# A change to a kernel

A Trainium2 kernel in raw Bass. Each change is traced through the code before it is run; then its result is given, and at the end why.

## The inputs

From the reference program:

~~~python
kernel_name = 'mk_seq_preln_d1_jaxref_r4_13ca23'
~~~

The reference program's inputs, by name, type and shape:

~~~text
L0_attn_x: float32 [8, 512, 256]
L0_attn_wq: float32 [256, 256]
L0_attn_wk: float32 [256, 256]
L0_attn_wv: float32 [256, 256]
L0_attn_wo: float32 [256, 256]
L0_attn_wg1: float32 [256, 128]
L0_attn_wg2: float32 [128, 256]
L0_attn_norm_w: float32 [256]
L0_ffn_centroids: float32 [8, 256]
L0_ffn_ln_g: float32 [8, 256]
L0_ffn_ln_b: float32 [8, 256]
L0_ffn_w1: float32 [8, 1024, 256]
L0_ffn_b1: float32 [8, 1024]
L0_ffn_w2: float32 [8, 256, 1024]
L0_ffn_b2: float32 [8, 256]
~~~

## The kernel

This version passes the check below. Parts that the changes do not touch are left out, as marked.

~~~python
from contextlib import ExitStack
from collections import namedtuple
import numpy as np
import concourse.bass as bass
from concourse import mybir
ALU = mybir.AluOpType
ACT = mybir.ActivationFunctionType
F32 = mybir.dt.float32
BF16 = mybir.dt.bfloat16
F32R = mybir.dt.float32r
I32 = mybir.dt.int32
U8 = mybir.dt.uint8
AX_X = mybir.AxisListType.X
P = 128
EPS = 1e-5
Step = namedtuple("Step", "half par of")
def before(s, n):
    v = s.par - n
    return Step(s.half + v // s.of, v % s.of, s.of)
def number(s):
    return s.half * s.of + s.par
def need(eng, sem, per, s, k):
    base = per * s.par + k + 1
    if not isinstance(s.half, int):
        eng.wait_ge(sem, s.half * (s.of * per) + base)
    elif s.of * per * s.half + base > 1:
        eng.wait_ge(sem, s.of * per * s.half + base)
def start_at_one(eng, sems):
    for s in sems:
        eng.sem_inc(s, 1)
def build_program(nc, x, wq, wk, wv, wo, wg1, wg2, norm_w, centroids_t, ln_g, ln_b, w1_t, b1, w2_t, b2, out):
    NSEQ, T, D = x.shape
# ... lines 33 to 35 left out
    TJ = T // P
    DC = D // P
    H = D // P
    NCH = H * TJ
    FC = F // P
    N = NSEQ * T
# ... lines 42 to 44 left out
    LEVELS = 7
    MASKED = 5
    HALF = P // 2
# ... lines 48 to 56 left out
    assert EARLY * T > E * (P - 1) + (NA - 1) * P
    assert D == 2 * P and T == 4 * P and G1 == P and NSEQ % 2 == 0 and E == 8
    rows = nc.dram_tensor("rows_by_expert", (E * REGION, RW), I32, kind="Internal").ap()
    ctx = ExitStack()
    with ctx:
        def sb(name, shape, dt):
            return ctx.enter_context(nc.sbuf_tensor(name, shape, dt))
        def sem(name):
            return ctx.enter_context(nc.semaphore(name))
        w2_sb = sb("w2_sb", [P, E * FC * D], F32)
        PHASE1_AB = 24576
        ARENA = 33808
        arena_at = -(-nc.sbuf_base // 32) * 32
        arena = sb("arena", [P, ARENA], F32)
        assert nc.sbuf_base == arena_at + 4 * ARENA
        class Layout:
            def __init__(self, at, end):
                self.at, self.end = at, end
            def take(self, n):
                self.at += n
                assert self.at <= self.end, (self.at, self.end)
                return arena[:, self.at - n:self.at]
            def take_rounded(self, name, n):
                self.take(n)
                return nc.alloc_sbuf_tensor_at(name, [P, n], F32R, offset=arena_at + 4 * (self.at - n))[:, :]
        lay = Layout(0, PHASE1_AB)
        x_sb = [lay.take(TJ * D) for _ in range(2)]
# ... lines 84 to 90 stand in the diff
            kq[i] = lay.take(2 * H * T)
            decay[i] = lay.take(2 * H * T)
            v_sb[i] = lay.take(TJ * D)
            gate[i] = lay.take(TJ * D)
            attn_t[i] = lay.take(NCH * P)
        take_of(0)
        wq_sb = lay.take(DC * D)
        wk_sb = lay.take(DC * D)
        wv_sb = lay.take(DC * D)
        wg1_sb = lay.take(DC * G1)
        wg2_sb = lay.take(D)
        dead_at = lay.at
        take_of(1)
        k_tok = lay.take((TJ - 1) * D)
        state = lay.take((TJ - 1) * D)
        lay = Layout(PHASE1_AB, ARENA)
        o_sb = lay.take(TJ * D)
# ... lines 108 to 114 stand in the diff
        mask_f = x1[:, 0:LEVELS * 2 * HALF]
        lay3 = Layout(0, dead_at)
        w1_now = [lay3.take(DC * F) for _ in range(SLOTS)]
        gathered = [lay3.take(RW + 2)[:, 0:RW] for _ in range(SLOTS)]
        h_sb = lay3.take(F)
        h_act = lay3.take(F)
        h_at = lay3.at - F
        lay3.at = dead_at - F
        h_low = lay3.take_rounded("h_low", F)
        h_high = nc.alloc_sbuf_tensor_at("h_high", [P, F], F32R, offset=arena_at + 4 * h_at)[:, :]
        lay4 = Layout(dead_at, PHASE1_AB)
        w2_high = [lay4.take_rounded(f"w2_high{i}", FC * D) for i in range(2)]
        w2_low = [lay4.take_rounded(f"w2_low{i}", FC * D) for i in range(2)]
# ... lines 128 to 141 left out
        ge_f = lay2.take(TS * E)
        by_ge = lay2.take(TS * E)
        per_tile = lay2.take(7 * TS)
        k_mix = [sb(f"k_mix{i}", [P, PAIRS * P], F32)[:, :] for i in range(2)]
        b2_sb = arena[:, h_at + F:h_at + F + E * D]
# ... lines 147 to 152 stand in the diff
        xl_t = [over_masks[:, i * DC * P:(i + 1) * DC * P] for i in range(2)]
        y_sb = over_masks[:, 2 * DC * P:2 * DC * P + D]
        norm_col = sb("norm_col", [P, DC], F32)
        cent_sb = sb("cent_sb", [P, DC * E], F32)
        g_col = sb("g_col", [P, E * DC], F32)
        b_col = sb("b_col", [P, E * DC], F32)
        b1_col = sb("b1_col", [P, E * FC], F32)
        aff = sb("aff", [P, TJ * E], F32)
        iota_e = sb("iota_e", [P, E], F32)
        iota_t = sb("iota_t", [P, TS], F32)
        iota_p = sb("iota_p", [P, 1], F32)
        minus_half = sb("minus_half", [P, 2 * TJ], F32)
        tile_expert = sb("tile_expert", [P, TS], I32)
        take_idx = sb("take_idx", [P, TS], I32)
        put_of = sb("put_of", [P, TS], I32)
        skip = sb("skip", [P, TS], F32)
        aff_best = sb("aff_best", [P, TJ], F32)
        stat = {n: sb(f"{n}_stat", [P, TJ, 6], F32) for n in "xou"}
        mom = {n: sb(f"{n}_mom", [P, TJ, 2], F32) for n in "xou"}
        var_eps = {n: sb(f"{n}_vareps", [P, (2 if n == "u" else 1) * TJ], F32) for n in "xou"}
        rstd = {n: sb(f"{n}_rstd", [P, (2 if n == "u" else 1) * TJ], F32) for n in "xou"}
        shift = {n: sb(f"{n}_shift", [P, (2 if n == "u" else 1) * TJ], F32) for n in "xou"}
        neg_mean = {n: sb(f"{n}_neg_mean", [P, TJ], F32) for n in "xou"}
        base_scale = sb("base_scale", [P, TJ], F32)
        bank_a = [ctx.enter_context(nc.psum_tensor(f"bank_a{i}", [P, 512], F32)) for i in range(2)]
# ... lines 178 to 190 left out
        s_const = sem("constants_ready")
# ... lines 192 to 194 left out
        s_stat = {n: sem(f"{n}_stats") for n in "xou"}
        s_mom = {n: sem(f"{n}_moments") for n in "xou"}
# ... lines 197 to 203 left out
        s_xn = sem("xn_ready")
        s_tp = sem("xn_transposed")
        s_xnt = sem("xnt_ready")
        s_kz = sem("kz_done")
        s_k = sem("k_ready")
        s_f = sem("f_ready")
        s_f0 = sem("decay0_ready")
        s_qz = sem("qz_done")
        s_qs = sem("q_sigmoid_ready")
        s_q = sem("q_ready")
        s_g1z = sem("g1z_done")
        s_g1 = sem("g1_ready")
        s_vz = sem("vz_done")
        s_v = sem("v_ready")
        s_gz = sem("gatez_done")
        s_gate = sem("gate_ready")
# ... lines 220 to 225 stand in the diff
        s_up = sem("level_update")
        s_mix = sem("keys_mixed")
        s_pick = sem("level_picked")
        s_wide = sem("wide_levels_picked")
        s_k7 = sem("k_transposed")
        s_kt = sem("k_tok_ready")
        s_kv = sem("kv_done")
        s_state = sem("state_ready")
        s_o = sem("o_done")
        s_og = sem("o_gated")
        s_on = sem("on_ready")
        s_ot = sem("on_transposed")
        s_ont = sem("ont_ready")
# ... lines 239 to 241 left out
        s_x1t = sem("x1t_ready")
        s_affz = sem("aff_done")
        s_best = sem("best_ready")
        s_aff = sem("aff_ready")
        s_alpha = sem("alpha_ready")
        s_base = sem("base_ready")
        s_zn = sem("zn_ready")
# ... lines 249 to 258 left out
        s_xl = sem("xl_ready")
        s_h = sem("h_done")
        s_hb = sem("h_biased")
        s_hr = sem("h_ready")
# ... lines 263 to 272 left out
        def tree(buf, l):
            n = H * T
            at = 0 if l == 0 else 2 * n - (2 * n >> l)
            return buf[:, at:at + (n >> l)]
        def factor(buf, h, l, second):
            n = P >> (l + 1)
            return strided(tree(buf, l), h * TJ * 2 * n + 1 - second, [2 * n, TJ], [2, n], [0, 2 ** l])
        def strided(base, at, *dims):
            return bass.AP(base.tensor, base.offset + at, [list(base.ap[0]), *[list(d) for d in dims]])
        K_EVEN, Q_EVEN, Q_ODD, K_ODD = 0, P, 2 * P, 3 * P
        PAIR = 4 * P
# ... lines 284 to 288 left out
        def chunk(buf, h, c, which):
            at = (h * TJ // 2 + c // 2) * PAIR + which[c % 2]
            return buf[:, at:at + P]
# ... lines 292 to 330 left out
        def pipeline(eng, step):
            def at(i):
# ... lines 333 to 335 left out
            for i in range(NSEQ + 1):
                at(i)
# ... lines 338 to 353 left out
        def _(sp):
# ... lines 355 to 364 left out
            for e in range(E):
                w = slice(e * FC * D, (e + 1) * FC * D)
                sp.dma_start(w2_sb[:, w], w2_t[:, w]).then_inc(s_w2, 16)
            def step(a, b, c, nxt):
                ahead = before(nxt, -1) if nxt is not None else None
                if ahead is not None and number(ahead) < NSEQ:
                    need_apart(sp, s_xn, TJ, a, TJ)
                    sp.dma_start(tiles(x_sb[ahead.par]), seq_rows(x_t, ahead)).then_inc(s_x[ahead.par], 16)
# ... lines 373 to 375 left out
                if a is None:
                    need(sp, s_o, 2, c, 2)
                    need(sp, s_og, 2, c, 2)
                    need(sp, s_state, 5, c, 5)
                    need(sp, s_dz, H, b, H)
                    need(sp, s_q0, 1, b, 1)
                    for n in range(SLOTS):
                        fetch_w1(tile(n))
            def fetch_w1(t):
                p = t.par
# ... lines 386 to 396 left out
        def _(pool):
            start_at_one(pool, [*s_ve.values(), *s_neg.values(), *s_rstd.values(), *s_shift.values(), s_sloti, s_tree, s_qk, s_q0, s_bscale])
# ... lines 399 to 408 left out
            own(pool.memset(ones[:, :], 1.0))
# ... lines 410 to 422 left out
            pool.sem_inc(s_const, 1)
            def make_masks():
                pool.memset(mask_f, 1.0).then_inc(s_setup, 1)
                for side in range(2):
                    pool.wait_ge(s_setup, made + 1 + side * 2 * LEVELS)
                    for l in range(LEVELS):
                        h = 2 ** l
                        for odd in range(2):
                            at = (2 * l + odd) * HALF
                            view = mask_f[:, at:at + HALF].rearrange("p (n h) -> p n h", h=h)
# ... lines 433 to 437 left out
                pool.wait_ge(s_setup, made + 1 + 4 * LEVELS)
                pool.sem_inc(s_mask, 1)
            def norm(n, s):
                need_apart(pool, s_mom[n], TJ, s, TJ)
                pool.tensor_scalar(neg_mean[n][:, :], mom[n][:, :, 0], -1.0, None, ALU.mult).then_inc(s_neg[n], 1)
# ... lines 443 to 447 left out
                pool.tensor_tensor(shift[n][:, :], neg_mean[n][:, :], rstd[n][:, :], ALU.mult).then_inc(s_shift[n], 1)
            def double_norm(s):
                need_apart(pool, s_mom["u"], TJ, s, TJ)
                pool.tensor_scalar(neg_mean["u"][:, :], mom["u"][:, :, 0], -1.0, None, ALU.mult).then_inc(s_neg["u"], 1)
                pool.tensor_scalar(var_eps["u"][:, 0:TJ], mom["u"][:, :, 1], EPS, None, ALU.add).then_inc(s_ve["u"], 1)
                pool.tensor_scalar(var_eps["u"][:, TJ:2 * TJ], mom["u"][:, :, 1], 1.0 + EPS, EPS * EPS, ALU.mult,
# ... lines 454 to 458 left out
                pool.tensor_tensor(shift["u"][:, :].rearrange("p (two j) -> p two j", two=2),
                                   neg_mean["u"][:, :].unsqueeze(1).broadcast_to([P, 2, TJ]),
                                   rstd["u"][:, :].rearrange("p (two j) -> p two j", two=2), ALU.mult).then_inc(s_shift["u"], 1)
                pool.tensor_scalar(base_scale[:, :], rstd["u"][:, 0:TJ], 1.0, None, ALU.add).then_inc(s_bscale, 1)
            def scatter_rows(c):
# ... lines 464 to 467 left out
                need_apart(pool, s_zn, TJ, c, TJ)
                need_apart(pool, s_base, TJ, c, TJ)
                need_apart(pool, s_alpha, 1, c, 1)
# ... lines 471 to 474 left out
            def step(a, b, c, nxt):
                if c is not None and b is not None:
                    need(pool, s_on, TJ, c, 0)
                    norm("o", c)
                if c is not None and number(c) > 0:
                    scatter_rows(before(c, 1))
                if a is None:
                    pool.wait_ge(s_idx, 2)
                    need(pool, s_o, 2, c, 2)
                    need(pool, s_state, 5, c, 5)
# ... lines 485 to 491 stand in the diff
                    for l in range(1, LEVELS + 1):
                        if l > 1:
# ... lines 494 to 499 stand in the diff
                    pool.tensor_tensor(split_chunks(qk), split_chunks(q_raw), keys(kq[a.par]), ALU.mult).then_inc(s_qk, 1)
                if c is not None:
                    need(pool, s_zn, TJ, c, 0)
                    need(pool, s_base, TJ, c, 0)
                    need(pool, s_aff, 1, c, 0)
                    double_norm(c)
                if a is None:
                    need(pool, s_on, TJ, b, 0)
                    norm("o", b)
                if nxt is not None:
                    need(pool, s_xn, TJ, nxt, 0)
# ... lines 511 to 518 stand in the diff
                pool.indirect_dma_start(out=gathered[p].bitcast(I32), out_offset=None, in_=rows,
                                        in_offset=bass.IndirectOffsetOnAxis(ap=take_idx[:, n:n + 1], axis=0)).then_inc(s_rows[p], 16)
            def target(n):
                p = n % SLOTS
                pool.wait_ge(s_rows[p], 16 * (n // SLOTS) + 16)
                pool.tensor_scalar(put_of[:, n:n + 1], gathered[p][:, 2 * D + 1:2 * D + 2], skip[:, n:n + 1], None, ALU.add).then_inc(s_put, 1)
# ... lines 525 to 545 left out
                turn(n)
            pool.wait_ge(s_row_out[1], 16 * TJ * (NSEQ - EARLY))
            pool.wait_ge(s_idx, 5)
            for n in range(NA - SLOTS, TILES):
                turn(n)
            for p in range(SLOTS):
# ... lines 552 to 558 stand in the diff
            def copy(dst, src):
                return act.activation(dst, src, ACT.Copy)
            def mix(b, l, h):
                need(act, s_lev, H * LEVELS, b, H * (l - 1) + h + 1 if l > 0 else 0)
                if l == 0:
                    need(act, s_k, H, b, h + 1)
                for odd in range(2):
                    if l > 0:
                        need(act, s_up, 2 * H * LEVELS, b, 2 * (H * (l - 1) + h) + odd + 1)
                    copy(mixed_to(k_mix[l % 2], h, l, odd), mixed_from(kq[b.par], h, l, odd)).then_inc(s_mix, 1)
            def wide_pick(b, l):
                h = 2 ** l
                need(act, s_lev, H * LEVELS, b, H * l + H)
                if l == MASKED:
                    need(act, s_at0, H, b, H)
                for odd in range(2):
                    for n in range(HALF // h):
                        p0 = (2 * n + odd) * h
                        scores = bank_l[l % 2][p0:p0 + h, :].rearrange("p (m two s) -> p m two s", m=PAIRS, two=2)[:, :, odd, n * h:(n + 1) * h]
                        copy(strided(attn_t[b.par][p0:p0 + h, :], (P if odd else h) + n * 2 * h, [2 * P, PAIRS], [1, h]), scores).then_inc(s_wide, 1)
# ... lines 579 to 581 left out
            def x_norm(a):
                need(act, s_shift["x"], 1, a, 1)
                need(act, s_tp, DC, a, 0)
                for j in range(TJ):
                    normed("x", tiles(xn)[:, j], x_sb[a.par], a, j, s_xn)
            def xn_copy(a, i):
# ... lines 588 to 590 left out
                copy(xn_t[:, i * T:(i + 1) * T], bank_a[i][:, :]).then_inc(s_xnt, 1)
            def k_sigmoid(a, h):
# ... lines 593 to 595 left out
                act.activation(keys(kq[a.par], h), split_chunks(bank_a[h][:, :]), ACT.Sigmoid).then_inc(s_k, 1)
            def one_minus_k(a, h):
                if h == 0:
                    need(act, s_up, 2 * H * LEVELS, before(a, 2), 2 * H * LEVELS)
                need(act, s_k, H, a, h + 1)
                act.activation(split_chunks(tree(decay[a.par], 0)[:, h * T:(h + 1) * T]), keys(kq[a.par], h), ACT.Copy,
                               bias=1.0, scale=-1.0).then_inc(s_f, 1)
            def q_sigmoid(a, h):
                need(act, s_qz, H, a, h + 1)
                if h == 0:
                    need(act, s_qk, 1, a, 0)
                    need(act, s_q0, 1, a, 0)
                act.activation(q_raw[:, h * T:(h + 1) * T], bank_a[h][:, :], ACT.Sigmoid).then_inc(s_qs, 1)
            def o_norm(c, j):
                need(act, s_shift["o"], 1, c, 1)
                normed("o", tiles(o_sb)[:, j], o_sb, c, j, s_on)
            def o_copy(c, i):
# ... lines 613 to 618 stand in the diff
                copy(g1_t, bank_a[0][:, :]).then_inc(s_g1, 1)
            def k_tok_copies(b):
                need(act, s_k7, 1, b, 1)
                need(act, s_kv, 2, b, 0)
                copy(k_tok[:, 0:512], bank_b[0][:, :]).then_inc(s_kt, 1)
                copy(k_tok[:, 512:768], bank_b[1][:, 0:256]).then_inc(s_kt, 1)
            def x1_copies(c):
                need(act, s_affz, 1, c, 0)
                for i in range(DC):
                    need(act, s_t2, DC, c, i + 1)
                    copy(x1_t[:, i * T:(i + 1) * T], bank_c[i][:, :]).then_inc(s_x1t, 1)
            def v_copy(a, i):
                if i == 0:
                    need(act, s_o, 2, before(a, 2), 2)
                need(act, s_vz, 2, a, i + 1)
                copy(v_sb[a.par][:, i * 512:(i + 1) * 512], bank_a[1 - i][:, :]).then_inc(s_v, 1)
            def gate_sigmoid(a, i):
                if i == 0:
# ... lines 637 to 642 stand in the diff
                n = number(c)
                copy(tiles(row_sb, RW)[:, :, 2 * D + 1], ids[:, n * TJ:(n + 1) * TJ]).then_inc(s_alpha, 1)
            def rows_of(c):
                need(act, s_shift["u"], 1, c, 1)
                need(act, s_bscale, 1, c, 1)
                n = number(c)
                if n > 0:
                    act.wait_ge(s_row_out[n > EARLY], 16 * TJ * (n - EARLY if n > EARLY else n))
                for j in range(TJ):
                    act.activation(tiles(row_sb, RW)[:, j, 0:D], tiles(x1)[:, j], ACT.Identity,
                                   bias=shift["u"][:, TJ + j:TJ + j + 1],
                                   scale=rstd["u"][:, TJ + j:TJ + j + 1]).then_inc(s_zn, 1)
                    act.activation(tiles(row_sb, RW)[:, j, D:2 * D], tiles(x1)[:, j], ACT.Identity,
                                   bias=shift["u"][:, j:j + 1], scale=base_scale[:, j:j + 1]).then_inc(s_base, 1)
            def step(a, b, c, nxt):
                def of(s, f, *args):
                    if s is not None:
                        f(s, *args)
# ... lines 661 to 684 left out
                    for h in range(H):
                        of(b, mix, l, h)
                of(b, wide_pick, 5)
                of(a, q_sigmoid, 1)
                of(b, wide_pick, 6)
# ... lines 690 to 702 stand in the diff
                if isinstance(t.half, int):
                    act.wait_ge(s_idx, 1 if number(t) < NA else 3)
                e = act.value_load(expert_of(t), min_val=0, max_val=E - 1)
                need(act, s_zt, 1, t, 1)
                need(act, s_h, 2, before(t, 2), 2)
                for i in range(DC):
                    act.activation(xl_t[t.par % 2][:, i * P:(i + 1) * P], bank_b[0][:, i * P:(i + 1) * P], ACT.Identity,
                                   bias=b_col[:, bass.ds(e * DC + i, 1)], scale=g_col[:, bass.ds(e * DC + i, 1)]).then_inc(s_xl, 1)
            def relu(t):
                need(act, s_ye, 1, t, 0)
                for i in range(2):
                    need(act, s_hb, 2, t, i + 1)
                    w = slice(i * F // 2, (i + 1) * F // 2)
                    act.activation((h_high if in_parts(t) else h_act)[:, w], h_sb[:, w], ACT.Relu).then_inc(s_hr, 1)
            def high_part(t):
                e = act.value_load(expert_of(t), min_val=0, max_val=E - 1)
                if isinstance(t.half, int) and number(t) in (NA, NA + 1):
                    need(act, s_o, 2, LAST_SEQ, 2)
                    need(act, s_og, 2, LAST_SEQ, 2)
                need(act, s_ye, 1, before(t, 2), 1)
                copy(w2_high[t.par % 2], w2_of(e)).then_inc(s_whi, 1)
            def turn(t):
                relu(t)
                if exists(before(t, -1)) and in_parts(before(t, -1)):
                    high_part(before(t, -1))
# ... lines 728 to 733 stand in the diff
            need(act, s_pick, 2 * MASKED, LAST_SEQ, 2 * MASKED)
            gains(tile(0))
            gains(tile(1))
            for j in range(TJ):
                o_norm(LAST_SEQ, j)
# ... lines 739 to 753 left out
        def _(pe):
            start_at_one(pe, [s_tp, s_kz, s_qz, s_g1z, s_vz, s_gz, s_dz, s_lev, s_k7, s_kv, s_o, s_ot, s_y, s_t2, s_affz, s_rank, s_zt, s_h, s_ye])
            def level(b, l, h):
                buf = kq[b.par]
                if l == 0:
                    need(pe, s_q0, 1, b, 1)
                need(pe, s_mix, 2 * H * LEVELS, b, 2 * (H * l + h + 1))
                if l <= MASKED + 1:
                    need(pe, s_pick, 2 * MASKED, b, 2 * max(l - 1, 0))
# ... lines 763 to 766 left out
            def transposes(a, i):
                need(pe, s_xn, TJ, a, TJ)
                need(pe, s_at0, H, a, 0)
                for j in range(TJ):
                    m = pe.transpose(bank_a[i][:, j * P:(j + 1) * P], tiles(xn)[:, j, i * P:(i + 1) * P], ident[:, :])
                m.then_inc(s_tp, 1)
            def channels(w, width, h, bank, i):
                return pe.matmul(bank[:, :], w[:, i * width + h * P:i * width + (h + 1) * P], xn_t[:, i * T:(i + 1) * T],
                                 start=(i == 0), stop=(i == DC - 1))
            def k_proj(a, h, i):
                need(pe, s_xnt, DC, a, max(h, i) + 1)
                m = channels(wk_sb, D, h, bank_a[h], i)
                if i == DC - 1:
                    m.then_inc(s_kz, 1)
            def q_proj(a, h, i):
                need(pe, s_k, H, a, h + 1)
                m = channels(wq_sb, D, h, bank_a[h], i)
                if i == DC - 1:
                    m.then_inc(s_qz, 1)
            def g1_proj(a, i):
                need(pe, s_q, H, a, 1)
                m = channels(wg1_sb, G1, 0, bank_a[0], i)
                if i == DC - 1:
                    m.then_inc(s_g1z, 1)
            def v_proj(a, half):
                if half == 0:
                    need(pe, s_q, H, a, 2)
                else:
                    need(pe, s_g1, 1, a, 1)
                for j in range(2):
                    for i in range(DC):
                        t0 = i * T + (2 * half + j) * P
                        m = pe.matmul(bank_a[1 - half][:, j * D:(j + 1) * D], xn_t[:, t0:t0 + P], wv_sb[:, i * D:(i + 1) * D],
                                      start=(i == 0), stop=(i == DC - 1))
                m.then_inc(s_vz, 1)
            def gate_proj(a, half):
                need(pe, s_g1, 1, a, 1)
                need(pe, s_v, 2, a, half + 1)
                for j in range(2):
                    t0 = (2 * half + j) * P
# ... lines 807 to 815 stand in the diff
                for c in range(TJ - 1):
                    for h in range(H):
                        n = c * H + h
                        m = pe.transpose(bank_b[n // 4][:, n % 4 * P:(n % 4 + 1) * P],
                                         chunk(kq[b.par], h, c, KEY), ident[:, :])
                m.then_inc(s_k7, 1)
            def key_values(b):
                need(pe, s_v, 2, b, 2)
                for c in range(TJ - 1):
                    for h in range(H):
                        n = c * H + h
                        if n % 4 == 0:
                            need(pe, s_kt, 2, b, n // 4 + 1)
                        if n == 4:
                            m.then_inc(s_kv, 1)
                        m = pe.matmul(bank_b[n // 4][:, n % 4 * P:(n % 4 + 1) * P], k_tok[:, n * P:(n + 1) * P],
                                      v_sb[b.par][:, n * P:(n + 1) * P], start=True, stop=True)
                m.then_inc(s_kv, 1)
            def outputs(b, half, between=None):
                need(pe, s_pick, 2 * MASKED, b, 2 * MASKED)
                need(pe, s_wide, 6, b, 6)
                need(pe, s_state, 5, b, 5)
                for c in (2 * half, 2 * half + 1):
                    for h in range(H):
                        dst = bank_b[half][:, c % 2 * D + h * P:c % 2 * D + (h + 1) * P]
                        t0 = h * T + c * P
                        if c > 0:
                            n = (c - 1) * H + h
                            pe.matmul(dst, chunk(kq[b.par], h, c, QUERY), state[:, n * P:(n + 1) * P], start=True, stop=False)
                        m = pe.matmul(dst, attn_t[b.par][:, t0:t0 + P], v_sb[b.par][:, c * D + h * P:c * D + (h + 1) * P],
# ... lines 846 to 851 left out
            def o_transposes(c, i):
                if i == 0:
                    need(pe, s_aff, 1, c, 0)
                else:
                    need(pe, s_x1t, DC, c, 0)
                    need(pe, s_slot, 2, c, 0)
                for j in range(TJ):
                    need(pe, s_on, TJ, c, TJ if i else j + 1)
                    m = pe.transpose(bank_c[i][:, j * P:(j + 1) * P], tiles(o_sb)[:, j, i * P:(i + 1) * P], ident[:, :])
                m.then_inc(s_ot, 1)
            def out_proj(c, half, j):
                need(pe, s_ont, DC, c, DC)
                for i in range(DC):
                    t0 = i * T + (2 * half + j) * P
                    m = pe.matmul(bank_c[half][:, j * D:(j + 1) * D], o_t[:, t0:t0 + P], wo_sb[:, i * D:(i + 1) * D],
# ... lines 867 to 875 left out
            def affinity(c, n):
                j, i = n // DC, n % DC
                if n == 0:
                    need(pe, s_x1t, DC, c, DC)
                m = pe.matmul(bank_c[0][:, j * E:(j + 1) * E], x1_t[:, i * T + j * P:i * T + (j + 1) * P],
                              cent_sb[:, i * E:(i + 1) * E], start=(i == 0), stop=(i == DC - 1))
                if n == DC * TJ - 1:
                    m.then_inc(s_affz, 1)
            def ranks(c):
                need(pe, s_route, 6, c, 6)
                need(pe, s_x1t, DC, c, DC)
                if number(c) in (EARLY - 1, NSEQ - 1):
                    pe.matmul(bank_c[1][:, E * TJ:E * (TJ + 1)], ones[:, :], upto5[:, :, TJ], start=True, stop=True).then_inc(s_total, 1)
                pe.matmul(bank_c[1][:, 0:E * TJ], earlier, hot5[:, :, 1:TJ + 1], start=True, stop=False)
                pe.matmul(bank_c[1][:, 0:E * TJ], ones[:, :], upto5[:, :, 0:TJ], start=False, stop=True).then_inc(s_rank, 1)
            def step(a, b, c, nxt):
                def of(s, f, *args):
                    if s is not None:
                        f(s, *args)
                if b is not None and isinstance(b.half, int) and number(b) == 0:
                    pe.wait_ge(s_wo, DC)
                    pe.wait_ge(s_small, 64)
                    for i in range(DC):
                        m = pe.matmul(bank_c[0][:, 0:E], ones[:, :], cent_sb[:, i * E:(i + 1) * E], start=(i == 0), stop=(i == DC - 1))
# ... lines 900 to 955 left out
            def z_transposes(t):
                p = t.par
                pe.wait_ge(s_rows[p], t.half * 16 + 16)
                need(pe, s_xl, DC, t, 0)
# ... lines 960 to 962 left out
            def up(t):
                need(pe, s_xl, DC, t, DC)
                pe.wait_ge(s_w1[t.par], t.half * 16 + 16)
                for k in range(FC):
                    if k % 4 == 0:
                        need(pe, s_hb, 2, before(t, 1), k // 4 + 1)
                    for i in range(DC):
                        m = pe.matmul(bank_a[k // 4][:, k % 4 * P:(k % 4 + 1) * P], w1_now[t.par][:, i * F + k * P:i * F + (k + 1) * P],
                                      xl_t[t.par % 2][:, i * P:(i + 1) * P], start=(i == 0), stop=(i == DC - 1))
                    if k % 4 == 3:
                        m.then_inc(s_h, 1)
            def down(t):
                p = t.par % 2
# ... lines 976 to 979 left out
                for k in range(FC):
                    if k % 4 == 0:
                        need(pe, s_hr, 2, t, k // 4 + 1)
# ... lines 983 to 985 left out
            def down_in_parts(t):
                p = t.par % 2
# ... lines 988 to 990 left out
                for k in range(FC):
                    if k % 4 == 0:
                        need(pe, s_hr, 2, t, k // 4 + 1)
                    h, w = slice(k * P, (k + 1) * P), slice(k * D, (k + 1) * D)
# ... lines 995 to 1002 left out
            def turn(t):
                if exists(before(t, -1)):
                    up(before(t, -1))
                if exists(before(t, -2)):
                    z_transposes(before(t, -2))
                if in_parts(t):
                    down_in_parts(t)
# ... lines 1010 to 1015 stand in the diff
            need(pe, s_og, 2, c, 2)
            z_transposes(tile(0))
            z_transposes(tile(1))
            ranks(LAST_BUT_ONE)
            need(pe, s_at0, H, c, H)
# ... lines 1021 to 1024 left out
            need(pe, s_pick, 2 * MASKED, c, 2 * MASKED)
            need(pe, s_wide, 6, c, 6)
# ... lines 1027 to 1033 left out
            for n in range(DC * TJ):
                affinity(c, n)
            turn(tile(3))
            ranks(c)
            for n in range(4, NA):
                turn(tile(n))
# ... lines 1040 to 1046 stand in the diff
                    dve.bn_stats(stat[n][:, j, :], tiles(src)[:, j]).then_inc(s_stat[n], 1)
            def moments(n, s):
                need(dve, s_shift[n], 1, s, 0)
                for j in range(TJ):
                    need_apart(dve, s_stat[n], TJ, s, j + 1)
                    dve.bn_aggr(mom[n][:, j, :], stat[n][:, j, :]).then_inc(s_mom[n], 1)
# ... lines 1053 to 1055 left out
            def x_stats(a):
                dve.wait_ge(s_x[a.par], a.half * 16 + 16)
                need(dve, s_mom["x"], TJ, a, 0)
                stats("x", x_sb[a.par], a)
            def update(b, l, h):
                need(dve, s_lev, H * LEVELS, b, H * l + h + 1)
                if l > 0:
                    need(dve, s_tree, LEVELS, b, l)
                    need(dve, s_up, 2 * H * LEVELS, b, 2 * (H * (l - 1) + h + 1))
                for second in range(2):
                    half = updated(kq[b.par], h, l, second)
                    dve.tensor_tensor(half, half, factor(decay[b.par], h, l, second), ALU.mult).then_inc(s_up, 1)
            def pick(b, l):
                if l == 0:
                    need_apart(dve, s_at0, H, b, H)
                else:
                    need_apart(dve, s_pick, 2 * MASKED, b, 2 * l)
                for odd in range(2):
                    m0 = (2 * l + odd) * PAIRS * HALF
# ... lines 1075 to 1080 stand in the diff
                dve.tensor_tensor(attn_t[a.par][:, h * T:(h + 1) * T].rearrange("p (n t) -> p n t", t=P),
                                  bank_a[1 - h][:, :].rearrange("p (n t) -> p n t", t=P),
                                  ident[:, :].unsqueeze(1).broadcast_to([P, TJ, P]), ALU.mult).then_inc(s_at0, 1)
            def affinities(c):
                need(dve, s_rstd["u"], 1, c, 1)
                need(dve, s_affz, 1, c, 1)
                dve.tensor_tensor(by_e(aff[:, :]), by_e(bank_c[0][:, 0:TJ * E]),
                                  rstd["u"][:, 0:TJ].unsqueeze(2).broadcast_to([P, TJ, E]), ALU.mult).then_inc(s_aff, 1)
                need(dve, s_aff, 1, c, 1)
                need(dve, s_alpha, 1, c, 0)
                dve.tensor_reduce(aff_best[:, :], by_e(aff[:, :]), AX_X, ALU.max).then_inc(s_best, 1)
            def route(c):
# ... lines 1093 to 1099 left out
                dve.scalar_tensor_tensor(out=by_e(is_max), in0=by_e(is_max), scalar=-float(E), in1=over_j(iota_e[:, :]),
                                         op0=ALU.mult, op1=ALU.add).then_inc(s_route, 1)
# ... lines 1102 to 1110 left out
                dve.tensor_tensor_scan(out=upto, data0=carry, data1=hot, initial=0.0, op0=ALU.mult, op1=ALU.add).then_inc(s_route, 1)
# ... lines 1112 to 1124 left out
            def tile_counts(region, more):
                own(dve.tensor_tensor(n_e, end_e, region, ALU.subtract))
# ... lines 1127 to 1129 left out
                own(dve.tensor_tensor_scan(out=t_upto, data0=ones[:, 0:E], data1=nt_e, initial=0.0, op0=ALU.mult, op1=ALU.add))
# ... lines 1131 to 1137 left out
            def tile_rows(region, n):
                number_1, sum_at, row = column_of(0, n), column_of(2, n), column_of(4, n)
                own(dve.tensor_tensor(at_e, nt_e, t_upto, ALU.subtract))
                own(dve.scalar_tensor_tensor(out=at_e, in0=at_e, scalar=float(P), in1=region, op0=ALU.mult, op1=ALU.add))
                own(dve.tensor_tensor(d_at[:, 0:E - 1], at_e[:, 1:E], at_e[:, 0:E - 1], ALU.subtract))
                own(dve.tensor_scalar(row_at[:, 0:1], at_e[:, 0:1], -float(P), None, ALU.add))
                own(dve.tensor_tensor(row_at[:, 1:2], row_at[:, 0:1], iota_p[:, 0:1], ALU.add))
                own(dve.tensor_tensor(table(by_ge, n), table(ge_f, n), over_tiles(d_at[:, 0:E - 1], n), ALU.mult))
                own(dve.tensor_reduce(sum_at, table(by_ge, n), AX_X, ALU.add))
                own(dve.scalar_tensor_tensor(out=row, in0=number_1, scalar=float(P), in1=sum_at, op0=ALU.mult, op1=ALU.add))
            def early_tables():
# ... lines 1149 to 1153 left out
                own(dve.tensor_tensor(rest_e[:, 1:E], t_upto[:, 1:E], t_upto[:, 0:E - 1], ALU.subtract))
                own(dve.tensor_copy(rest_e[:, 0:1], t_upto[:, 0:1]))
                own(dve.scalar_tensor_tensor(out=rest_e, in0=rest_e, scalar=float(P), in1=region_e, op0=ALU.mult, op1=ALU.add))
            def last_tables(part):
# ... lines 1158 to 1165 left out
                else:
                    own(dve.tensor_tensor(d_last[:, 0:E - 1], end_e[:, 1:E], end_e[:, 0:E - 1], ALU.subtract))
                    own(dve.tensor_scalar(last_e[:, 0:1], end_e[:, 0:1], -1.0, None, ALU.add))
                    own(dve.tensor_tensor(table(by_ge, n), table(ge_f, n), over_tiles(d_last[:, 0:E - 1], n), ALU.mult))
# ... lines 1170 to 1172 left out
                    own(dve.scalar_tensor_tensor(out=beyond, in0=iota_t[:, 0:n], scalar=1.0, in1=number_1, op0=ALU.add, op1=ALU.subtract))
                    own(dve.scalar_tensor_tensor(out=row, in0=beyond, scalar=float(P), in1=row, op0=ALU.mult, op1=ALU.add))
                    own(dve.tensor_tensor(row, row, last_row, ALU.is_gt))
                    dve.tensor_scalar(skip[:, NA:TS], row, float(SKIP), None, ALU.mult).then_inc(s_idx, 1)
            def slots(c):
# ... lines 1178 to 1182 left out
                dve.tensor_tensor(by_e(place), bank_c[1][:, 0:E * TJ].rearrange("p (e j) -> p j e", e=E),
                                  hot5[:, :, 1:TJ + 1].rearrange("p e j -> p j e"), ALU.mult).then_inc(s_slot, 1)
                need(dve, s_slot, 2, c, 1)
                dve.tensor_reduce(slot_f[:, n * TJ:(n + 1) * TJ], by_e(place), AX_X, ALU.add).then_inc(s_slot, 1)
            def centre():
                dve.wait_ge(s_csum, 1)
                cent = cent_sb[:, :].rearrange("p (c e) -> p c e", e=E)
                dve.scalar_tensor_tensor(out=cent, in0=bank_c[0][:, 0:E].unsqueeze(1).broadcast_to([P, DC, E]), scalar=-1.0 / D,
                                         in1=cent, op0=ALU.mult, op1=ALU.add).then_inc(s_cent, 1)
            def decays(a, h):
                need(dve, s_f, H, a, h + 1)
                f = tree(decay[a.par], 0)[:, h * T:(h + 1) * T]
                dve.scalar_tensor_tensor(out=f, in0=f, scalar=0.5, in1=f, op0=ALU.is_equal,
                                         op1=ALU.subtract).then_inc(s_f0, 1)
            def q_mult(a, h):
                need(dve, s_qs, H, a, h + 1)
                dve.tensor_tensor(q_raw[:, h * T:(h + 1) * T], bank_a[h][:, :], q_raw[:, h * T:(h + 1) * T],
                                  ALU.mult).then_inc(s_q, 1)
            def residual(c, half):
                need(dve, s_y, 2, c, half + 1)
                if half == 0:
                    dve.wait_ge(s_xres, number(c) * 16 + 16)
                    need(dve, s_zn, TJ, c, 0)
                    need(dve, s_base, TJ, c, 0)
                    need(dve, s_t2, DC, c, 0)
                w = slice(half * 512, half * 512 + 512)
# ... lines 1209 to 1214 stand in the diff
                    for h in range(H):
                        n = c * H + h
                        if h == 0:
                            need(dve, s_state, 5, b, 2 * c - 1)
                        if n == 4:
                            need(dve, s_kv, 2, b, 2)
                        dve.scalar_tensor_tensor(out=state[:, n * P:(n + 1) * P], in0=state[:, (n - H) * P:(n - H + 1) * P],
                                                 scalar=f7[:, h * TJ + c:h * TJ + c + 1],
                                                 in1=bank_b[n // 4][:, n % 4 * P:(n % 4 + 1) * P],
                                                 op0=ALU.mult, op1=ALU.add).then_inc(s_state, 1)
            def gating(b, i):
                if i == 0:
                    need(dve, s_gate, 2, b, 2)
                    need(dve, s_ot, DC, b, 0)
                need(dve, s_o, 2, b, i + 1)
                w = slice(i * 512, i * 512 + 512)
                dve.scalar_tensor_tensor(out=o_sb[:, w], in0=bank_b[i][:, :], scalar=QSCALE, in1=gate[b.par][:, w],
                                         op0=ALU.mult, op1=ALU.mult).then_inc(s_og, 1)
            def step(a, b, c, nxt):
                def of(s, f, *args):
                    if s is not None:
                        f(s, *args)
                def output(b, affinities_of=None, diagonal_of=None):
                    of(diagonal_of, attn_diagonal, 0)
                    of(b, gating, 0)
                    if b is not None:
                        need(dve, s_og, 2, b, 1)
# ... lines 1242 to 1251 left out
                if c is not None and b is not None:
                    need(dve, s_og, 2, c, 2)
# ... lines 1254 to 1278 left out
                if a is None:
                    states(b)
                    output(b, c)
                    route(c)
                    need(dve, s_og, 2, b, 2)
                    sums("o", o_sb, (2, 3))
                    moments("o", b)
# ... lines 1286 to 1291 stand in the diff
                    centre()
                output(b, c, a)
                of(c, route)
                if b is None:
                    dve.wait_ge(s_mask, 1)
                    dve.tensor_copy(masks[:, :].rearrange("p (l m s) -> p l m s", m=PAIRS, s=HALF),
                                    mask_f.rearrange("p (l s) -> p l s", s=HALF).unsqueeze(2).broadcast_to([P, 2 * LEVELS, PAIRS, HALF])).then_inc(s_mask, 1)
# ... lines 1299 to 1301 left out
            for i in range(DC):
                dve.tensor_scalar(wo_sb[:, i * D:(i + 1) * D], wo_sb[:, i * D:(i + 1) * D], norm_col[:, i:i + 1], None,
                                  ALU.mult).then_inc(s_wo, 1)
            pipeline(dve, step)
            def bias_h(t, n):
# ... lines 1307 to 1309 left out
                need(dve, s_hr, 2, t, 0)
# ... lines 1311 to 1314 left out
                dve.tensor_tensor(h_sb[:, n * 512:(n + 1) * 512].rearrange("p (k t) -> p k t", t=P),
                                  bank_a[n][:, :].rearrange("p (k t) -> p k t", t=P),
                                  b.unsqueeze(2).broadcast_to([P, FC // 2, P]), ALU.add).then_inc(s_hb, 1)
            def finish(t):
                p = t.par
# ... lines 1320 to 1326 left out
                dve.scalar_tensor_tensor(out=y_out[p], in0=y_sb, scalar=gathered[p][:, 2 * D:2 * D + 1],
                                         in1=gathered[p][:, D:2 * D], op0=ALU.mult, op1=ALU.add).then_inc(s_yo, 1)
            def w2_low_part(t):
                e = dve.value_load(expert_of(t), min_val=0, max_val=E - 1)
                need(dve, s_whi, 1, t, 1)
                dve.tensor_tensor(w2_low[t.par % 2], w2_of(e), w2_high[t.par % 2], ALU.subtract).then_inc(s_wlo, 1)
            def h_low_part(t, n):
                need(dve, s_ye, 1, t, 0)
                need(dve, s_hb, 2, t, n + 1)
                need(dve, s_hr, 2, t, n + 1)
                w = slice(n * 512, (n + 1) * 512)
                dve.scalar_tensor_tensor(out=h_low[:, w], in0=h_sb[:, w], scalar=0.0, in1=h_high[:, w],
                                         op0=ALU.max, op1=ALU.subtract).then_inc(s_hlo, 1)
# ... lines 1340 to 1384 left out
def kernel(**inputs):
# ... lines 1386 to 1394 left out
    E, F, D = g["ffn_w1"].shape
# ... lines 1396 to 1413 left out
~~~

## The check

Each version is built for the chip and then run in the instruction-level simulator with its race detector on. The run must end, and the outputs must be finite and agree with the reference within bounds. A version can fail by a data race, a semaphore race, a deadlock, NaN or inf, wrong values, a read of memory that it has not written, or a refusal by the build. The simulator fills memory that was never written with NaN and refuses most reads of bytes that still belong to an earlier tile. The race detector takes semaphore waits and drains, with what follows from them, as order. Queue order serves between TensorE's matmuls and transposes, except in the row-tile case below; on another engine it does not order a compute instruction's write after an earlier compute instruction's read, whatever the distance. It also counts as data races, when nothing orders them, two engines on one PSUM bank and 32-partition quadrant, reads included; two matmuls from different row tiles of one tiling mode into one bank and quadrant; and two Pool instructions in which different Q7 cores both read or both write the same 16 partitions, the cores being counted from each operand's start partition. A wait on an engine's compute instruction covers its earlier compute instructions. Most reads of SBUF or PSUM bytes last written under another tensor's name are refused, padding included.

## Change 1, to the kernel above

~~~diff
--- before.py
+++ after.py
@@ -84,7 +84,8 @@
         xn = lay.take(TJ * D)
         xn_t = lay.take(DC * T)
         q_raw = lay.take(H * T)
-        qk = lay.take(H * T)
+        qk_low = lay.take_rounded("qk_low", H * T)
+        qk = arena[:, lay.at - H * T:lay.at]
         g1_t = lay.take(T)
         kq, decay, v_sb, gate, attn_t = ([None, None] for _ in range(5))
         def take_of(i):
@@ -108,7 +109,8 @@
         o_t = lay.take(DC * T)
         x_res = lay.take(TJ * D)
         x1 = lay.take(TJ * D)
-        x1_t = lay.take(DC * T)
+        x1_t = o_t
+        qk_high = lay.take_rounded("qk_high", H * T)
         wo_sb = lay.take(DC * D)
         lay2 = Layout(lay.at, ARENA - TJ * RW)
         row_sb = Layout(ARENA - TJ * RW, ARENA).take(TJ * RW)
@@ -147,6 +149,7 @@
         assert h_at + F + E * D <= dead_at - F
         ident = sb("ident", [P, P], F32)
         ones = sb("ones", [P, P], F32)
+        ones_r = sb("ones_rounded", [P, P], F32R)
         masks = sb("masks", [P, LEVELS * NCH * HALF], U8)
         y_out = [k_mix[i // 2][:, i % 2 * D:(i % 2 + 1) * D] for i in range(SLOTS)]
         over_masks = masks[:, :].bitcast(F32)
@@ -220,6 +223,9 @@
         s_qk = sem("qk_ready")
         s_tree = sem("decay_tree")
         s_q0 = sem("q0_ready")
+        s_qkhi = sem("qk_high_ready")
+        s_qklo = sem("qk_low_ready")
+        s_ones = sem("ones_rounded")
         s_dz = sem("diag_summed")
         s_at0 = sem("attn_diag_set")
         s_lev = sem("level_scores")
@@ -485,7 +491,7 @@
                     pool.wait_ge(s_row_out[0], 16 * TJ * EARLY)
                     for n in range(SLOTS):
                         gather(n)
-                if a is not None:
+                def decay_tree():
                     dec = decay[a.par]
                     need(pool, s_f0, H, a, H)
                     need(pool, s_state, 5, before(a, 2), 5)
@@ -494,6 +500,9 @@
                             need(pool, s_tree, LEVELS, a, l - 1)
                         two = tree(dec, l - 1).rearrange("p (n two) -> p n two", two=2)
                         pool.tensor_tensor(tree(dec, l), two[:, :, 0], two[:, :, 1], ALU.mult).then_inc(s_tree, 1)
+                if a is not None:
+                    if b is not None:
+                        decay_tree()
                     need(pool, s_q, H, a, H)
                     need(pool, s_k, H, a, H)
                     need(pool, s_dz, H, a, 0)
@@ -511,8 +520,11 @@
                     norm("x", nxt)
                 if a is not None:
                     need(pool, s_o, 2, before(a, 2), 2)
+                    need(pool, s_f0, H, a, H)
                     pool.tensor_tensor(queries(kq[a.par]), q_raw.rearrange("p (m s) -> p m s", s=2 * P),
-                                       tree(dec, 0).rearrange("p (m s) -> p m s", s=2 * P), ALU.mult).then_inc(s_q0, 1)
+                                       tree(decay[a.par], 0).rearrange("p (m s) -> p m s", s=2 * P), ALU.mult).then_inc(s_q0, 1)
+                    if b is None:
+                        decay_tree()
             def gather(n):
                 p = n % SLOTS
                 need(pool, s_yo, 1, Step(n // SLOTS - 1, p, SLOTS), 1)
@@ -552,7 +564,7 @@
                 pool.wait_ge(s_out[p], 16 * ((TILES - p + SLOTS - 1) // SLOTS))
         @block.scalar
         def _(act):
-            start_at_one(act, [s_wide, s_mix, s_xn, s_f, s_on, s_xnt, s_k, s_qs, s_g1, s_v, s_gate, s_kt, s_ont, s_x1t, s_alpha, s_zn, s_base, s_xl, s_hr])
+            start_at_one(act, [s_wide, s_qkhi, s_mix, s_xn, s_f, s_on, s_xnt, s_k, s_qs, s_g1, s_v, s_gate, s_kt, s_ont, s_x1t, s_alpha, s_zn, s_base, s_xl, s_hr])
             act.dma_start(wg1_sb.rearrange("p (c n) -> p c n", c=DC), wg1.rearrange("(c p) n -> p c n", p=P)).then_inc(s_wvg, 16)
             act.dma_start(wv_sb.rearrange("p (c n) -> p c n", c=DC), wv.rearrange("(c p) n -> p c n", p=P)).then_inc(s_wvg, 16)
             act.dma_start(wg2_sb, wg2).then_inc(s_wvg, 16)
@@ -613,6 +625,7 @@
                 need(act, s_ot, DC, c, i + 1)
                 if i == 0:
                     need(act, s_y, 2, c, 0)
+                    need(act, s_affz, 1, c, 0)
                 copy(o_t[:, i * T:(i + 1) * T], bank_c[i][:, :]).then_inc(s_ont, 1)
             def g1_copy(a):
                 need(act, s_g1z, 1, a, 1)
@@ -637,6 +650,10 @@
                     need(act, s_og, 2, before(a, 2), 2)
                 need(act, s_gz, 2, a, i + 1)
                 act.activation(gate[a.par][:, i * 512:(i + 1) * 512], bank_a[1 - i][:, :], ACT.Sigmoid).then_inc(s_gate, 1)
+            def qk_high_part(a, h):
+                need(act, s_qk, 1, a, 1)
+                need(act, s_dz, H, a, 0)
+                copy(qk_high[:, h * T:(h + 1) * T], qk[:, h * T:(h + 1) * T]).then_inc(s_qkhi, 1)
             def alphas(c):
                 need(act, s_best, 1, c, 1)
                 act.activation(tiles(row_sb, RW)[:, :, 2 * D], aff_best[:, :], ACT.Sigmoid)
@@ -690,13 +707,21 @@
                 of(b, k_tok_copies)
                 of(a, g1_copy)
                 of(a, v_copy, 0)
+                if b is not None:
+                    of(a, qk_high_part, 0)
                 of(a, v_copy, 1)
+                if b is None:
+                    of(a, qk_high_part, 0)
+                of(a, qk_high_part, 1)
                 of(a, gate_sigmoid, 0)
                 of(c, x1_copies)
                 of(a, gate_sigmoid, 1)
-                of(nxt, x_norm)
+                if b is not None:
+                    of(nxt, x_norm)
                 of(a, mix, 0, 0)
                 of(a, mix, 0, 1)
+                if b is None:
+                    of(nxt, x_norm)
                 of(c, rows_of)
                 of(c, alphas)
             def gains(t):
@@ -728,6 +753,8 @@
                 if exists(before(t, -2)):
                     gains(before(t, -2))
             x_norm(Step(0, 0, 2))
+            act.wait_ge(s_const, 1)
+            copy(ones_r[:, :], ones[:, :]).then_inc(s_ones, 1)
             pipeline(act, step)
             act.wait_ge(s_small, 64)
             act.sem_inc(s_whi, 1 + NA)
@@ -807,9 +834,11 @@
                     m = pe.matmul(bank_a[1 - half][:, j * D:(j + 1) * D], g1_t[:, t0:t0 + P], wg2_sb[:, :], start=True, stop=True)
                 m.then_inc(s_gz, 1)
             def diagonal(a, h):
-                need(pe, s_qk, 1, a, 1)
+                need(pe, s_qkhi, H, a, h + 1)
+                need(pe, s_qklo, H, a, h + 1)
                 need(pe, s_gate, 2, a, h + 1)
-                pe.matmul(bank_a[1 - h][:, :], ones[:, :], qk[:, h * T:(h + 1) * T], start=True, stop=True).then_inc(s_dz, 1)
+                pe.matmul(bank_a[1 - h][:, :], ones_r[:, :], qk_high[:, h * T:(h + 1) * T], start=True, stop=False)
+                pe.matmul(bank_a[1 - h][:, :], ones_r[:, :], qk_low[:, h * T:(h + 1) * T], start=False, stop=True).then_inc(s_dz, 1)
             def k_transposes(b):
                 need(pe, s_up, 2 * H * LEVELS, b, 2 * H * LEVELS)
                 need(pe, s_og, 2, b, 0)
@@ -1010,6 +1039,7 @@
                 else:
                     down(t)
             pe.wait_ge(s_const, 1)
+            pe.wait_ge(s_ones, 1)
             pe.wait_ge(s_wqk, 32)
             pipeline(pe, step)
             c = LAST_SEQ
@@ -1040,7 +1070,7 @@
             rounds(pe, turn)
         @block.vector
         def _(dve):
-            start_at_one(dve, [*s_stat.values(), *s_mom.values(), s_f0, s_q, s_up, s_pick, s_state, s_og,
+            start_at_one(dve, [*s_stat.values(), *s_mom.values(), s_qklo, s_f0, s_q, s_up, s_pick, s_state, s_og,
                                s_x1, s_at0, s_aff, s_best, s_route, s_slot, s_hb, s_yb, s_yo])
             def sums(n, src, js):
                 for j in js:
@@ -1075,6 +1105,10 @@
                     mask = masks[:, m0:m0 + PAIRS * HALF].rearrange("p (m n h) -> p m n h", m=PAIRS, h=2 ** l)
                     scores = bank_l[l % 2][:, :].rearrange("p (m two s) -> p m two s", m=PAIRS, two=2)[:, :, odd, :]
                     dve.copy_predicated(picked(attn_t[b.par], l, odd), mask, scores.rearrange("p m (n h) -> p m n h", h=2 ** l)).then_inc(s_pick, 1)
+            def qk_low_part(a, h):
+                need(dve, s_qkhi, H, a, h + 1)
+                w = slice(h * T, (h + 1) * T)
+                dve.tensor_tensor(qk_low[:, w], qk[:, w], qk_high[:, w], ALU.subtract).then_inc(s_qklo, 1)
             def attn_diagonal(a, h):
                 need(dve, s_o, 2, before(a, 2), 2)
                 need(dve, s_dz, H, a, h + 1)
@@ -1209,6 +1243,7 @@
                 dve.tensor_tensor(x1[:, w], bank_c[half][:, :], x_res[:, w], ALU.add).then_inc(s_x1, 1)
             def states(b):
                 need(dve, s_kv, 2, b, 1)
+                need(dve, s_tree, LEVELS, b, LEVELS)
                 f7 = tree(decay[b.par], LEVELS)
                 dve.tensor_copy(state[:, 0:D], bank_b[0][:, 0:D]).then_inc(s_state, 1)
                 for c in range(1, TJ - 1):
@@ -1286,6 +1321,8 @@
                     return
                 of(b, states)
                 of(nxt, x_stats)
+                for h in range(H):
+                    of(a, qk_low_part, h)
                 if nxt is None:
                     early_tables()
                 if b is not None and c is None:
~~~

### Trace

1. Hunks in order.
- Layout A: `qk_low` is a rounded tensor on the old `qk` words, and `qk` becomes an arena view of them.
- Layout B: `x1_t = o_t`, and `qk_high` takes the freed 1024 words.
- `ones_r`: 128 F32R words per partition.
- Semaphores `s_qkhi`, `s_qklo`, `s_ones`.
- Pool: the tree becomes `decay_tree()`. It runs first when b exists and after `s_q0` when b is None; the queries gain a `s_f0` wait.
- Act: initial count for `s_qkhi`; `o_copy` waits on `s_affz`; `qk_high_part` is added and placed in `step`; `x_norm` moves behind `mix` in step 0; `ones_r` is copied.
- PE: `diagonal` becomes two F32R matmuls, and a `s_ones` wait is added.
- Vector: initial count for `s_qklo`; `qk_low_part`; `states` waits on `s_tree`; the low parts follow `x_stats`.

2. Layout arithmetic, with D=256, T=512, TJ=4, H=DC=2. x_sb is 0..2048, xn to 3072, xn_t to 4096, q_raw to 5120, qk_low to 6144, g1_t to 6656. `take_of(0)` adds 7168, giving 13824. The weights add 2048, so `dead_at` is 15872. `take_of(1)` gives 23040, and k_tok and state bring it to 24576, exactly PHASE1_AB. `qk = arena[:, lay.at - H * T:lay.at]` is 5120..6144, the same bytes as qk_low. In layout B, 1024 words leave and 1024 enter, so wo_sb does not move.

3. SBUF space grows by 512 bytes. With FC=8: w2_sb 65536, arena 135232, k_mix 4096, three 128-word constants 1536, masks 3584, in all 209984. The Trainium skill's SBUF page gives about 208 KiB usable, leaving about 2,800 bytes. The small columns up to `minus_half`, without the TS ones, are about 650. Statistics and `aff_best` are about 660, and 32-byte rounding about 230. That leaves roughly 1300 bytes for five TS-wide tensors, or TS up to about 65. TS is defined in left-out lines. The lay2 room bounds it: 30208 to 33808 less 4*RW is about 1540 words, and ge_f, by_ge and per_tile take 23*TS, so TS is below 67. Five such tensors need at most 1340 bytes. At that bound the sum is about at the limit, and any base reservation is not shown.

4. Are the bytes of `qk` ever read under the wrong name? Pool writes `qk` through the arena over all chunks. Act copies qk[h] to qk_high[h]. Vector waits `need(dve, s_qkhi, H, a, h + 1)`, reads qk[h] and writes qk_low[h]. Act's read of half 1 while Vector writes half 0 touches words 5632..6144 against 5120..5632, which are disjoint. PE reads only qk_low and qk_high. The next sequence starts with Pool's full write of `qk` before any arena read. The names hold on each trip.

5. Counts. Both new semaphores start at 1 with H=2 per sequence. For number 0, h=0, `need` asks 0+1+1=2, met by the first increment. For h=1 it asks 3. For number 3, h=1, it asks 6+2+1=9 = 1+8. A looped half adds half*of*2, the same arithmetic. `s_ones` has no initial count and is waited at 1, which only the copy can meet.

6. Reuse of the buffers. Pool's next `qk` write follows `need(pool, s_dz, H, a, 0)`, all earlier diagonals. Those followed s_qklo, which followed s_qkhi, so the Act and Vector reads are covered. Act's next qk_high write has its own `need(act, s_dz, H, a, 0)`. Vector's next qk_low write comes after s_qkhi and so inherits this wait. The in-place subtraction has equal patterns at equal addresses in fp32 from one partition start, so there is no shifted overlap and no quadrant mismatch.

7. Matmul legality. Both operands are F32R, the output is 512 fp32 words, one bank, and the pair is `start=True, stop=False` then `start=False, stop=True` on the same bank and columns, adjacent on PE. The PSUM page's accumulation rule gives high+low. The bank for h=0 is bank_a[1], last read by `gate_sigmoid(a, 0)`; `need(pe, s_gate, 2, a, h + 1)` is kept. Ones are exact after rounding and the residual carries the lost bits, so the values stay close to fp32. `ones_r` is written after `act.wait_ge(s_const, 1)` and read after `pe.wait_ge(s_ones, 1)`.

8. `x1_t = o_t`: can an x1 copy overwrite o_t while out_proj reads it? `x1_copies` waits s_t2 for c. Those transposes need x1 from `residual`, which waits `s_y`; a wait on that PE instruction also covers the earlier out_proj. In the other direction, `o_copy` i=0 waits `need(act, s_affz, 1, c, 0)`, count number(c)+1, meaning every previous affinity is complete. Is this a cycle? `o_transposes(c, 0)` already needs `s_aff` of the previous sequence, which follows that same s_affz, so it adds no later dependency.

9. Moved tree. In step 0 it runs after q0. Its readers are `update` for l>0, with its s_tree wait, and `states`, which now has `need(dve, s_tree, LEVELS, b, LEVELS)` before f7. Level 0 of the tree comes from `decays`; Pool's queries read it after the added `s_f0` wait. One_minus_k of a+2 waits all updates, which include s_tree up to level 6, hence tree(1)'s read of level 0 is past. The queries' read of it precedes s_q0, which PE's level waits on before any s_lev and s_up.

10. Deadlock through the new order. The Act stream is v_copy 0, high 0, v_copy 1, high 1, gate 0. High 0 needs s_qk; Pool needs s_q, s_k, s_f0 and old s_dz, all fed by instructions earlier on Act and Vector. The low parts come after `states(b)` and `x_stats(nxt)`. States needs s_kv, fed by `k_tok_copies`, ahead of g1_copy on Act; x_stats needs a load whose buffer was freed by an earlier s_xn. PE's diagonal would close a cycle if it stood before key_values, and that order is in left-out lines. Gate_proj needs only s_v and s_g1. Step 0 has no b, and `x_norm(nxt)` behind `mix` waits on a Pool norm that Pool reaches after s_qk; mix 0 needs only s_k and old s_lev. No cycle shows.

11. Last step: `fetch_w1` covers words 0..8192, over qk_low. SP waits `need(sp, s_dz, H, b, H)`, the last reader of qk_low, and s_q0. The w1 loads then rewrite those words under the arena name. qk_high lies above PHASE1_AB and is not reused in the printed lines.

12. Weighing: no printed line gives a fault. The riskiest new access is Vector's write of qk_low over qk, closed by `need(dve, s_qkhi, H, a, h + 1)`; next is the o_t sharing, closed by the s_affz and s_t2 waits. The remaining risk is the left-out PE order and the SBUF sum. The forecast is a pass.

Verdict before the run: it passes the check (chance of passing: 80 in 100).

### Result

The version passed the check. It also gave the right result on a Trainium2 chip.

## Why change 1 passed

A near version failed with a data race:

~~~text
RaceCondition: Single-core race (core 0)
READ(arena) without proper synchronization with prior op WRITE(arena) which is Pool instruction #67, but this READ is only synchronized with Pool instructions through #66.
Prior Instruction I-644 :  PL TensorTensor wait:S[decay_tree]>=7 out=[dt.float32@arena_set+10736:[[33808, 128], [1, 8]]] in=[dt.float32@arena_set+10720:[[33808, 128], [2, 8]], dt.float32@arena_set+10721:[[33808, 128], [2, 8]]] op=AluOpType.mult  update:S[decay_tree]++1
[cut]
~~~

From that version to this one:

~~~diff
--- before.py
+++ after.py
@@ -1244,4 +1244,5 @@
             def states(b):
                 need(dve, s_kv, 2, b, 1)
+                need(dve, s_tree, LEVELS, b, LEVELS)
                 f7 = tree(decay[b.par], LEVELS)
                 dve.tensor_copy(state[:, 0:D], bank_b[0][:, 0:D]).then_inc(s_state, 1)
~~~

The fragile place is the move of `decay_tree()` behind `s_q0` when `b is None`. Previously every tree ran on Pool before the `s_q0` increment, and `level` waits on `s_q0`. The path through `s_up` and the key matmuls to `states` therefore covered the whole tree, because a wait on an engine's compute instruction covers its earlier compute instructions (the check's rule).

For the first sequence `s_q0` now comes first and covers no tree write. What still reaches `states` is `s_kv`, back through the key transposes to all of `s_up`. `update` waits `need(dve, s_tree, LEVELS, b, l)` only for l = 1 to 6, so values up to 7. The write of level 7 raises the semaphore to 8, and `f7` reads exactly that level.

The near version's message fits. The Pool write waits for `decay_tree>=7`, and the read is covered through #66 but not #67. Its output at word 10736 is `decay[0]` at 8704 plus 2048 - 16, eight words wide: tree level 7. The message does not print the reading instruction; the one added line identifies it as a `state` update with `scalar=f7[...]`. That line, `need(dve, s_tree, LEVELS, b, LEVELS)`, waits for 8 on the first sequence and closes the gap. This version also gave the right result on the chip; the near version on a chip: not run.

The trace in hindsight. The forecast was right. Step 9 decided it: it found the tree after q0 in step 0, saw that updates reach only level 6, and named the added wait before `f7`. It did not spell out that `s_q0` used to cover level 7.

Step 10 is false in "all fed by instructions earlier on Act and Vector": the old `s_dz` is incremented by the PE matmul in `diagonal`. Step 12 ranks the `qk_low` write as riskiest, whereas the near version failed at the tree.

Steps 3 and 10 rested partly on left-out lines, for TS and any base reservation, and for the PE order. The build and the passing run settle that space suffices and that no deadlock occurs.

To carry over. When a producer is moved behind a semaphore increment that used to cover it, list every reader and check that its remaining waits reach the producer's last write of what it reads, here for `f7` tree level 7 and not just level 6.
